# A change to a kernel

A Trainium2 kernel in raw Bass. Each change is traced through the code before it is run; then its result is given, and at the end why.

## The inputs

From the reference program:

~~~python
kernel_name = 'mk_seq_preln_d1_jaxref_r4_1765f0'
~~~

The reference program's inputs, by name, type and shape:

~~~text
L0_attn_sequence_output: float32 [2, 4096, 256]
L0_attn_Wq: float32 [256, 256]
L0_attn_bq: float32 [256]
L0_attn_Wk: float32 [256, 256]
L0_attn_bk: float32 [256]
L0_attn_Wv: float32 [256, 256]
L0_attn_bv: float32 [256]
L0_ffn_bn_gamma: float32 [256]
L0_ffn_bn_beta: float32 [256]
L0_ffn_w_q: float32 [2048, 256]
L0_ffn_keys_p: float32 [8, 64, 2, 128]
L0_ffn_down: float32 [16384, 256]
L0_ffn_up: float32 [16384, 256]
~~~

## The kernel

This version passes the check below. Parts that the changes do not touch are left out, as marked.

~~~python
import concourse.bass as bass
from concourse import mybir
from contextlib import ExitStack
def window_attention_peer_kernel(
    nc: bass.Bass,
    x: bass.AP,
    wq_t: bass.AP,
    bq: bass.AP,
    wk_t: bass.AP,
    bk: bass.AP,
    wv: bass.AP,
    bv: bass.AP,
    gamma: bass.AP,
# ... lines 14 to 20 stand in the diff
    u32 = mybir.dt.uint32
    ALU = mybir.AluOpType
    ACT = mybir.ActivationFunctionType
    AX = mybir.AxisListType
    P = 128
    NB, S, H = x.shape
    HC = H // P
    W = 2
    QS = P - 2 * W
    STEPS = (S - P) // QS + 1
# ... lines 31 to 34 left out
    NH = 8
    K = 8
    NK = keys_t.shape[2]
# ... lines 38 to 43 stand in the diff
            return ctx.enter_context(nc.sbuf_tensor(name, shape, dt))
        def sem(name):
            return ctx.enter_context(nc.semaphore(name))
        x_s = x.rearrange("b s d -> s b d")
        x2_d = nc.dram_tensor("x2_scratch", (NB, S, H), f32, kind="Internal").ap()
        ln2_d = nc.dram_tensor("ln2_scratch", (NB, S, H), f32, kind="Internal").ap()
        x2_s = x2_d.rearrange("b s d -> s b d")
        ln2_s = ln2_d.rearrange("b s d -> s b d")
        x2_t = x2_d.rearrange("b s d -> (b s) d")
# ... lines 53 to 76 stand in the diff
            for d in dims:
# ... lines 78 to 91 stand in the diff
        xr = [shared(NB, H) for _ in range(2)]
        ln = shared(NB, H)
        lnT = shared(HC, NB, P)
        gT = shared(HC, NB * P)
# ... lines 96 to 110 left out
        nmax = sb("nmax", [P, NB])
        rsum = [sb(f"rsum{i}", [P, NB]) for i in range(2)]
# ... lines 113 to 137 stand in the diff
        ps_v = [bank[3][:, 0:H + 1], bank[2][:, 0:H + 1]]
        ps_s = bank[4][:, 0:NB * P].rearrange("p (b t) -> p b t", b=NB)
        ps_pt = bank[5][:, 0:NB * P].rearrange("p (b t) -> p b t", b=NB)
        ps_o = bank[6][:, :].rearrange("p (b d) -> p b d", b=NB)
        ps_w = bank[7][:, 0:HC * H].rearrange("p (c n) -> p c n", c=HC)
        ps_c = bank[1][:, 0:HC]
        ps_u = bank[3][:, 0:HC]
        ps_bqk = bank[2][:, 0:1]
# ... lines 146 to 154 stand in the diff
        xr_in = [sem(f"xr_in{i}") for i in range(2)]
        x2_out = [sem(f"x2_out{i}") for i in range(2)]
# ... lines 157 to 164 stand in the diff
        mv_set = sem("mv_set")
        xa_seen = sem("xa_seen")
# ... lines 167 to 196 left out
        fold_done = sem("fold_done")
        fold_copied = sem("fold_copied")
        last_step = sem("last_step")
        last_added = sem("last_added")
        stat_done = sem("stat_done")
# ... lines 202 to 209 stand in the diff
        pair_ready = sem("pair_ready")
        best_ready = sem("best_ready")
        besti_ready = sem("besti_ready")
        pos_ready = sem("pos_ready")
# ... lines 214 to 236 stand in the diff
        def wait_apart(eng, s, value):
# ... lines 238 to 248 stand in the diff
        def rounds(eng, first, last, body, regular_from, regular_to):
            for i in range(first, regular_from):
                body(i // 2, i % 2)
            with eng.Fori(regular_from // 2, (regular_to + 1) // 2) as half:
                body(half, 0)
                body(half, 1)
# ... lines 255 to 262 stand in the diff
                for dst, src in ((wqT_sb, wq_t), (wkT_sb, wk_t), (wvu_sb[:, :, 0:H], wv)):
                    sp.dma_start(dst, src.rearrange("(c p) n -> p c n", p=P)).then_inc(weights_in, 16)
# ... lines 265 to 267 left out
                sp.dma_start(bv_sb[:, :], bv.rearrange("(a n) -> a n", a=1).broadcast_to([P, H])).then_inc(weights_in, 16)
            def attention(half, par):
                i = 2 * half + par
                if is_step(i + 2):
                    wait(sp, ln_ready, i + 1)
                    sp.dma_start(xa[par], x_s[bass.ds(QS * (i + 2), P), :, :]).then_inc(xa_in[par], 16)
                if is_step(i - 4):
                    n = i - 4
                    lo, hi = kept_rows(n)
                    wait(sp, ln2_ready, n + 1)
                    sp.dma_start(ln2_s[bass.ds(QS * n + lo, hi - lo), :, :], ln2[par][lo:hi]).then_inc(ln2_out[par], 16)
                if is_step(i - 1):
                    wait(sp, x2_ready, i - 2)
                    sp.dma_start(xr[1 - par], x_s[bass.ds(QS * (i - 1), P), :, :]).then_inc(xr_in[1 - par], 16)
                if is_step(i - 2):
                    n = i - 2
                    lo, hi = kept_rows(n)
                    wait(sp, x2_ready, n + 1)
                    sp.dma_start(x2_s[bass.ds(QS * n + lo, hi - lo), :, :], x2[par][lo:hi]).then_inc(x2_out[par], 16)
            attention(-1, 0)
            weights()
# ... lines 289 to 344 stand in the diff
                i = 2 * half + par
                if is_step(i - 1):
                    xb = xr[1 - par]
                    wait(pool, xr_in[1 - par], 16 * (half + par))
                    g.tensor_tensor(xb, xb, bv_sb[:, :].unsqueeze(1).broadcast_to([P, NB, H]),
                                    ALU.add).then_inc(xb_ready, 1)
# ... lines 351 to 356 left out
                if known(n) and n == 0:
                    g.tensor_tensor(acc_edge[:, 0, 0, :], l2[:, 0:H], l2[:, H:2 * H], ALU.add).then_inc(stats_added, 1)
                    g.tensor_tensor(sq_f, l2, l2, ALU.mult).then_inc(sq_ready, 1)
                    wait(pool, sq_ready, 1)
                    g.tensor_tensor(acc_edge[:, 0, 1, :], sq_f[:, 0:H], sq_f[:, H:2 * H], ALU.add).then_inc(stats_added, 1)
                elif known(n) and n == 1:
                    g.tensor_copy(acc_mid[:, 0, :], l2).then_inc(stats_added, 1)
                    g.tensor_tensor(acc_mid[:, 1, :], l2, l2, ALU.mult).then_inc(stats_added, 1)
                else:
                    wait(pool, stats_added, 2 * n)
                    g.tensor_tensor(sq_f, l2, l2, ALU.mult).then_inc(sq_ready, 1)
                    g.tensor_tensor(acc_mid[:, 0, :], acc_mid[:, 0, :], l2, ALU.add).then_inc(stats_added, 1)
# ... lines 369 to 393 stand in the diff
            pe.wait_ge(const_ready, 1)
# ... lines 395 to 426 left out
            def attention(half, par):
# ... lines 428 to 482 left out
            pe.wait_ge(fold_copied, 2)
            column_sums(lambda s: acc_edge[:, 0, s, :], 0, 0, True, False)
            pe.wait_ge(stats_added, 2 * (STEPS - 2))
# ... lines 486 to 488 left out
            column_sums(lambda s: acc_edge[:, 1, s, :], 2, 0, False, False)
# ... lines 490 to 524 stand in the diff
            def copy_products():
                act.wait_ge(a_done, 1)
                a(a_sb[:, :, :], ps_w, ACT.Copy, scale=SCALE)
                act.wait_ge(weights_done, 1)
                a(c_sb[:, :], ps_c, ACT.Copy, scale=SCALE)
                a(wvu_sb[:, :, H], ps_u, ACT.Copy, scale=SCALE).then_inc(a_ready, 1)
            def copy_fold(n):
                c, u0 = n // 2, NH * (n % 2)
                act.wait_ge(fold_done, n + 1)
                a(fold[:, c, u0 * NK:(u0 + NH) * NK], ps_fold[n][:, :], ACT.Copy).then_inc(fold_copied, 1)
            def attention(half, par):
# ... lines 536 to 553 left out
                if is_step(i + 1):
                    wait(act, s_done, i + 1)
                    wait(act, t_done, i + 2)
                    a(lnT, ps_t, ACT.Copy).then_inc(lnT_ready, 1)
                if is_step(i):
                    wait(act, nmax_ready, i + 1)
                    for b in range(NB):
                        last = a(pr[:, b, :], sm[:, b, :], ACT.Exp, bias=nmax[:, b:b + 1],
                                 accum_out=rsum[par][:, b:b + 1])
                    last.then_inc(p_ready, 1)
            attention(-1, 1)
            copy_products()
# ... lines 566 to 606 stand in the diff
            v.memset(mv[:, :, :], 1.0).then_inc(mv_set, 1)
            dve.wait_ge(mv_set, 1)
            def root(var, y, sa, sb_, count, base, steps, between=()):
                fill = list(between)
                done = [0]
                def then(ins):
# ... lines 613 to 616 left out
                    wait(dve, count, base + done[0])
# ... lines 618 to 639 left out
            def attention(half, par):
                i = 2 * half + par
                fill = []
# ... lines 643 to 694 left out
                if is_step(i):
# ... lines 696 to 699 left out
                    for b in range(NB):
                        last = v.scalar_tensor_tensor(sm[:, b, :], ps_s[:, b, :], vu[par][:, b, H:H + 1],
# ... lines 702 to 749 left out
            count[0] += 10
# ... lines 751 to 783 stand in the diff
                def then(*group):
# ... lines 785 to 851 stand in the diff
    import concourse.bacc as bacc
# ... lines 853 to 864 stand in the diff
    args = [nc.dram_tensor(n, a.shape, mybir.dt.from_np(a.dtype), kind="ExternalInput").ap()
            for n, a in arrays.items()]
    shape = arrays["x"].shape
# ... lines 868 to 871 left out
~~~

## The check

Each version is built for the chip and then run in the instruction-level simulator with its race detector on. The run must end, and the outputs must be finite and agree with the reference within bounds. A version can fail by a data race, a semaphore race, a deadlock, NaN or inf, wrong values, a read of memory that it has not written, or a refusal by the build. The simulator fills memory that was never written with NaN and refuses most reads of bytes that still belong to an earlier tile.

## Change 1, to the kernel above

~~~diff
--- before.py
+++ after.py
@@ -14,7 +14,8 @@
     beta: bass.AP,
     w_query: bass.AP,
     keys_t: bass.AP,
-    table: bass.AP,
+    down_t: bass.AP,
+    up_c: bass.AP,
     out: bass.AP,
 ):
     f32 = mybir.dt.float32
@@ -38,6 +39,14 @@
     UNITS = 2 * NH
     TOKENS = NB * S
     TILES = TOKENS // P
+    GT = 2 * P
+    GROUPS = TOKENS // GT
+    SEL = NH * K
+    CH = NK * NK // P
+    HK = NK // 2
+    ST = 16
+    CS, PS = CH // ST, P // ST
+    TS = ST // 2
     ctx = ExitStack()
     with ctx:
         def sb(name, shape, dt=f32):
@@ -53,24 +62,27 @@
         ln2_t = ln2_d.rearrange("b s d -> (b s) d")
         out_t = out.rearrange("b s d -> (b s) d")
         ident = sb("ident", [P, P])
-        half_ident = sb("half_ident", [P, P])
         band = sb("band", [P, P])
         valid = sb("valid", [P, 3])
         iota8 = sb("iota8", [P, K])
+        iota_rows = sb("iota_rows", [P, P])
+        iota_cols = sb("iota_cols", [P, 2, HK])
         ones = sb("ones", [P, P])
-        a_sb = sb("a_sb", [P, HC, H])
         c_sb = sb("c_sb", [P, HC])
-        wvu_sb = sb("wvu_sb", [P, HC, H + 1])
         bqk = sb("bqk", [P, HC])
         bqk_sb = sb("bqk_sb", [P, 1])
         bq_sb = sb("bq_sb", [P, HC])
         bk_sb = sb("bk_sb", [P, HC])
-        bv_sb = sb("bv_sb", [P, H])
         gamma_sb = sb("gamma_sb", [P, HC])
         beta_sb = sb("beta_sb", [P, HC])
         fold = sb("fold", [P, HC, UNITS * NK])
-        rows = sb("rows", [P, NH, K, 2 * H])
-        flat = rows[:, :, :, :].rearrange("p a b c -> p (a b c)")
+        arena = sb("arena", [P, 4, CH * H])
+        down = arena[:, 0, :].rearrange("p (k c e) -> p k c e", k=HC, c=CH)
+        up = arena[:, 1, :].rearrange("p (c d) -> p c d", c=CH)
+        gates = [arena[:, 2 + i, :].rearrange("p (c t) -> p c t", c=CH) for i in range(2)]
+        wquery_sb = arena[:, 1, 0:UNITS * H].rearrange("p (u d) -> p u d", u=UNITS)
+        keys_sb = arena[:, 1, UNITS * H:UNITS * (H + NK)].rearrange("p (u k) -> p u k", u=UNITS)
+        flat = arena[:, 2:4, :].rearrange("p a b -> p (a b)")
         spot = [0]
         def shared(*dims):
             n = 1
@@ -78,14 +90,15 @@
                 n *= d
             v = flat[:, spot[0]:spot[0] + n]
             spot[0] += n
-            assert spot[0] <= NH * K * 2 * H
+            assert spot[0] <= 2 * CH * H
             names = "abcd"[:len(dims)]
             if len(dims) == 1:
                 return v
             return v.rearrange(f"p ({' '.join(names)}) -> p {' '.join(names)}",
                                **{c: d for c, d in zip(names, dims)})
-        wquery_sb = shared(UNITS, H)
-        keys_sb = shared(UNITS, NK)
+        a_sb = shared(HC, H)
+        wvu_sb = shared(HC, H + 1)
+        bv_sb = shared(H)
         wqT_sb = shared(HC, H)
         wkT_sb = shared(HC, H)
         xa = [shared(NB, H) for _ in range(2)]
@@ -113,25 +126,27 @@
         rcp = sb("rcp", [P, NB])
         bs = sb("bs", [P, 9, HC])
         mean, ex2, msq, bvar, inv, bs_a, bs_b, factor, shift = (bs[:, n, :] for n in range(9))
-        lnb = [sb(f"lnb{i}", [P, H]) for i in range(2)]
-        xres = [sb(f"xres{i}", [P, H]) for i in range(2)]
+        lnb = [sb(f"lnb{i}", [P, 2, H]) for i in range(2)]
+        lnr = sb("lnr", [P, 2, H])
         lnbT = sb("lnbT", [P, HC, P])
+        lnT2 = [sb(f"lnT2{i}", [P, HC, GT]) for i in range(2)]
+        xres = [sb(f"xres{i}", [P, 2, H]) for i in range(2)]
         top = sb("top", [P, UNITS, K])
         topi = sb("topi", [P, UNITS, K], u32)
         pair = sb("pair", [P, NH, K * K])
         best = sb("best", [P, NH, K])
-        besti = sb("besti", [P, NH * K], u32)
-        pos = sb("pos", [P, 2, NH * K], u32)
-        hot = sb("hot", [P, 2, NH * K, K])
-        hotv = sb("hotv", [P, 2, NH * K, K])
-        part = sb("part", [P, 2, NH * K])
-        idx = [sb(f"idx{i}", [P, NH * K], u32) for i in range(2)]
-        tanh = [sb(f"tanh{i}", [P, NH * K]) for i in range(2)]
-        hid = [sb(f"hid{i}", [P, NH * K]) for i in range(2)]
-        gel = [sb(f"gel{i}", [P, NH * K]) for i in range(2)]
-        coef = [sb(f"coef{i}", [P, NH * K]) for i in range(2)]
-        diag = [sb(f"diag{i}", [P, K, P]) for i in range(2)]
-        outb = [sb(f"outb{i}", [P, H]) for i in range(2)]
+        besti = sb("besti", [P, SEL], u32)
+        pos = sb("pos", [P, 2, SEL], u32)
+        hot = sb("hot", [P, 2, SEL, K])
+        part = sb("part", [P, 2, SEL])
+        upper = sb("upper", [P, SEL])
+        codes = sb("codes", [P, 3, 2, SEL])
+        codesT = [sb(f"codesT{i}", [P, 3, P // 2]) for i in range(2)]
+        rows_hot = [sb(f"rows_hot{i}", [P, PS, P]) for i in range(2)]
+        cols_hot = [sb(f"cols_hot{i}", [P, PS, 2 * HK]) for i in range(2)]
+        cols_gate = [sb(f"cols_gate{i}", [P, PS, 2 * HK]) for i in range(2)]
+        gel = [sb(f"gel{i}", [P, CS, GT]) for i in range(2)]
+        wgt = [sb(f"wgt{i}", [P, CS, GT]) for i in range(2)]
         bank = [ctx.enter_context(nc.psum_tensor(f"bank{i}", [P, 512], f32)) for i in range(8)]
         ps_t = bank[0][:, :].rearrange("p (c b t) -> p c b t", c=HC, b=NB)
         ps_g = bank[1][:, :].rearrange("p (m t) -> p m t", m=HC)
@@ -146,9 +161,11 @@
         ps_fold = [bank[7], bank[7], bank[1], bank[3]]
         ps_stat = [[bank[2], bank[4]], [bank[5], bank[7]]]
         ps_bt = bank[0][:, 0:HC * P].rearrange("p (c t) -> p c t", c=HC)
+        ps_ct = bank[0][:, 0:3 * P].rearrange("p (a t) -> p a t", a=3)
         ps_sim = [bank[1], bank[2]]
-        ps_ln = [bank[6][:, 0:H], bank[3][:, 0:H]]
-        ps_y = [bank[4][:, 0:H], bank[5][:, 0:H]]
+        ps_hid = [bank[3], bank[4]]
+        ps_gate = [bank[5], bank[6]]
+        ps_y = bank[7][:, :].rearrange("p (u d) -> p u d", u=2)
         weights_in = sem("weights_in")
         fold_in = sem("fold_in")
         xa_in = [sem(f"xa_in{i}") for i in range(2)]
@@ -157,8 +174,9 @@
         ln2_out = [sem(f"ln2_out{i}") for i in range(2)]
         lnb_in = [sem(f"lnb_in{i}") for i in range(2)]
         xres_in = [sem(f"xres_in{i}") for i in range(2)]
-        rows_in = [sem(f"rows_in{h}") for h in range(NH)]
-        tail_in = [sem(f"tail_in{i}") for i in range(2)]
+        lnr_in = sem("lnr_in")
+        down_in = sem("down_in")
+        up_in = sem("up_in")
         out_done = [sem(f"out_done{i}") for i in range(2)]
         const_step = sem("const_step")
         const_ready = sem("const_ready")
@@ -202,8 +220,7 @@
         bs_step = sem("bs_step")
         norm_ready = sem("norm_ready")
         bt_done = sem("bt_done")
-        lnbT_ready = sem("lnbT_ready")
-        psln_ready = sem("psln_ready")
+        bt_read = sem("bt_read")
         sim_done = sem("sim_done")
         top_ready = sem("top_ready")
         topi_ready = sem("topi_ready")
@@ -214,23 +231,29 @@
         hot_ready = sem("hot_ready")
         hotv_ready = sem("hotv_ready")
         part_ready = sem("part_ready")
-        idx_ready = sem("idx_ready")
-        early_step = sem("early_step")
-        early_ready = sem("early_ready")
+        upper_ready = sem("upper_ready")
+        codes_ready = sem("codes_ready")
         tanh_ready = sem("tanh_ready")
-        hid_ready = sem("hid_ready")
+        ct_done = sem("ct_done")
+        ct_read = sem("ct_read")
+        rt_done = sem("rt_done")
+        rt_read = sem("rt_read")
+        hits_ready = sem("hits_ready")
+        cols_ready = sem("cols_ready")
+        gate_done = sem("gate_done")
+        gate_read = sem("gate_read")
+        hid_done = sem("hid_done")
         gel_ready = sem("gel_ready")
-        coef_ready = sem("coef_ready")
-        diag_ready = sem("diag_ready")
-        rows_used = sem("rows_used")
-        outb_ready = sem("outb_ready")
+        wgt_ready = sem("wgt_ready")
+        y_done = sem("y_done")
+        y_added = sem("y_added")
         block = ctx.enter_context(nc.Block())
         def known(i):
             return isinstance(i, int)
         def is_step(i):
             return not known(i) or 0 <= i < STEPS
-        def is_tile(t):
-            return not known(t) or 0 <= t < TILES
+        def is_group(g):
+            return not known(g) or 0 <= g < GROUPS
         def wait(eng, s, value):
             if not known(value) or value > 0:
                 eng.wait_ge(s, value)
@@ -238,11 +261,6 @@
             if not known(value) or value > 0:
                 eng.wait_ge(s, value)
                 eng.nop(nofuse=True)
-        def parts(t):
-            last = known(t) and t == TILES - 1
-            whole = range(K)
-            cut = [whole[0:4], whole[4:6], whole[6:8]] if last else [whole]
-            return [(h, whole) for h in range(NH - 1)] + [(NH - 1, ks) for ks in cut]
         def kept_rows(n):
             edge = known(n)
             return (0 if edge and n == 0 else W), (P if edge and n == STEPS - 1 else P - W)
@@ -255,8 +273,10 @@
             for i in range(regular_to + 1, last + 1):
                 body(i // 2, i % 2)
         A_FROM, A_TO = 4, 29
-        B_FROM, B_TO = 4, 61
-        EARLY = 2
+        CODES_AT = (TS + 1, 1)
+        INPUT_AT = (TS + 3, TS + 5)
+        KEYS_AT, PAIRS_AT, NAMES_AT, TANH_AT = (2, 4), 5, 7, 6
+        B_FROM, B_TO = 2, 27
         @block.sync
         def _(sp):
             def weights():
@@ -289,56 +309,70 @@
             attention(-1, 1)
             sp.dma_start(wquery_sb, w_query.rearrange("(u p) n -> p u n", p=P)).then_inc(fold_in, 16)
             sp.dma_start(keys_sb, keys_t).then_inc(fold_in, 16)
-            rounds(sp, 0, STEPS + 3, attention, 6, A_TO)
-            def load_tile(half, par):
-                t = 2 * half + par
-                wait(sp, bt_done, t - 1)
-                wait(sp, psln_ready, t - 1)
-                sp.dma_start(lnb[par][:, :], ln2_t[bass.ds(P * t, P), :]).then_inc(lnb_in[par], 16)
-            for par in range(2):
-                sp.wait_ge(ln2_out[par], 16)
-            load_tile(0, 0)
+            for i in range(2):
+                attention(0, i)
+            sp.dma_start(down, down_t.rearrange("(k p) (c e) -> p k c e", p=P, c=CH)).then_inc(down_in, 16)
+            rounds(sp, 2, STEPS + 3, attention, 6, A_TO)
+            def load_choices(g, par):
+                wait(sp, bt_done, 2 * (g - 1))
+                sp.dma_start(lnb[par][:, :, :], ln2_t[bass.ds(GT * g, GT), :].rearrange("(u p) d -> p u d", p=P)
+                             ).then_inc(lnb_in[par], 16)
+            sp.wait_ge(ln2_out[0], 32)
+            sp.wait_ge(ln2_out[1], 16)
+            load_choices(0, 0)
+            sp.wait_ge(fold_done, 4)
+            sp.dma_start(up, up_c.rearrange("(c p) d -> p c d", p=P)).then_inc(up_in, 16)
             for par in range(2):
                 n = (STEPS + 1 - par) // 2
                 sp.wait_ge(x2_out[par], 16 * n)
                 sp.wait_ge(ln2_out[par], 16 * n)
             def experts(half, par):
-                t = 2 * half + par
-                if is_tile(t + 1):
-                    load_tile(half + par, 1 - par)
-                if is_tile(t):
-                    wait(sp, outb_ready, t - 1)
-                    sp.dma_start(xres[par][:, :], x2_t[bass.ds(P * t, P), :]).then_inc(xres_in[par], 16)
-                if is_tile(t - 1):
-                    wait(sp, outb_ready, t)
-                    sp.dma_start(out_t[bass.ds(P * (t - 1), P), :], outb[1 - par][:, :]).then_inc(out_done[1 - par], 16)
-            rounds(sp, 0, TILES, experts, B_FROM, B_TO)
+                r = 2 * half + par
+                if is_group(r + 3) and not (known(r) and r < -2):
+                    load_choices(r + 3, 1 - par)
+                if is_group(r + 2):
+                    wait(sp, rt_done, 2 * (r + 2))
+                    sp.dma_start(lnr[:, :, :], ln2_t[bass.ds(GT * (r + 2), GT), :].rearrange("(u p) d -> p u d", p=P)
+                                 ).then_inc(lnr_in, 16)
+                if is_group(r - 1):
+                    wait(sp, y_added, r)
+                    sp.dma_start(out_t[bass.ds(GT * (r - 1), GT), :].rearrange("(u p) d -> p u d", p=P),
+                                 xres[1 - par][:, :, :]).then_inc(out_done[1 - par], 16)
+                if is_group(r + 1):
+                    wait(sp, out_done[1 - par], 16 * (half + par))
+                    sp.dma_start(xres[1 - par][:, :, :], x2_t[bass.ds(GT * (r + 1), GT), :].rearrange("(u p) d -> p u d", p=P)
+                                 ).then_inc(xres_in[1 - par], 16)
+            rounds(sp, -2, GROUPS, experts, B_FROM, B_TO)
             for par in range(2):
-                sp.wait_ge(out_done[par], 16 * TILES // 2)
+                sp.wait_ge(out_done[par], 16 * GROUPS // 2)
         @block.gpsimd
         def _(pool):
             g = nc.gpsimd
             g.memset(ident[:, :], 0.0).then_inc(const_step, 1)
-            g.memset(half_ident[:, :], 0.0).then_inc(const_step, 1)
             g.memset(band[:, :], 0.0).then_inc(const_step, 1)
             g.memset(valid[:, :], 1.0).then_inc(const_step, 1)
             g.iota(iota8[:, :], [[1, K]], base=0, channel_multiplier=0,
                    allow_small_or_imprecise_dtypes=True).then_inc(const_step, 1)
-            pool.wait_ge(const_step, 5)
+            g.iota(iota_rows[:, :], [[1, P]], base=0, channel_multiplier=0,
+                   allow_small_or_imprecise_dtypes=True).then_inc(const_step, 1)
+            g.iota(iota_cols[0:P // 2, :, :], [[1, 2 * HK]], base=0, channel_multiplier=0,
+                   allow_small_or_imprecise_dtypes=True).then_inc(const_step, 1)
+            pool.wait_ge(const_step, 6)
+            g.iota(iota_cols[P // 2:P, :, :], [[1, 2 * HK]], base=-HK, channel_multiplier=0,
+                   allow_small_or_imprecise_dtypes=True).then_inc(const_step, 1)
+            pool.wait_ge(const_step, 7)
             g.affine_select(out=ident[:, :], in_=ident[:, :], compare_op=ALU.not_equal, fill=1.0,
                             base=0, pattern=[[-1, P]], channel_multiplier=1).then_inc(const_step, 1)
             g.affine_select(out=band[:, :], in_=band[:, :], compare_op=ALU.is_ge, fill=FAR,
                             base=W, pattern=[[-1, P]], channel_multiplier=1).then_inc(const_step, 1)
             g.affine_select(out=valid[:, 0:3:2], in_=valid[:, 0:3:2], compare_op=ALU.is_ge, fill=0.0,
                             base=P - W - 1, pattern=[[0, 2]], channel_multiplier=-1).then_inc(const_step, 1)
-            pool.wait_ge(const_step, 8)
+            pool.wait_ge(const_step, 10)
             g.affine_select(out=band[:, :], in_=band[:, :], compare_op=ALU.is_ge, fill=FAR,
                             base=W, pattern=[[1, P]], channel_multiplier=-1).then_inc(const_step, 1)
             g.affine_select(out=valid[:, 1:3], in_=valid[:, 1:3], compare_op=ALU.is_ge, fill=0.0,
                             base=-W, pattern=[[0, 2]], channel_multiplier=1).then_inc(const_step, 1)
-            g.affine_select(out=half_ident[:, :], in_=half_ident[:, :], compare_op=ALU.not_equal, fill=0.5,
-                            base=0, pattern=[[-1, P]], channel_multiplier=1).then_inc(const_step, 1)
-            pool.wait_ge(const_step, 11)
+            pool.wait_ge(const_step, 12)
             g.memset(ones[:, :], 1.0).then_inc(const_ready, 1)
             pool.wait_ge(weights_in, 16 * 8)
             def attention(half, par):
@@ -369,25 +403,18 @@
                     wait(pool, sq_ready, n)
                     g.tensor_tensor(acc_mid[:, 1, :], acc_mid[:, 1, :], sq_f, ALU.add).then_inc(stats_added, 1)
             rounds(pool, 1, STEPS + 1, attention, 6, A_TO)
-            def gather(half, par):
-                t = 2 * half + par
-                if known(t) and t == 0:
-                    wait_apart(pool, early_ready, 1)
-                else:
-                    wait_apart(pool, idx_ready, t + 1)
-                for h in range(NH):
-                    if known(t) and t == 0 and h == EARLY:
-                        wait_apart(pool, idx_ready, 1)
-                    wait_apart(pool, rows_used, NH * (t - 1) + h + 1)
-                    for k in range(K):
-                        landed = rows_in[h]
-                        if known(t) and t == TILES - 1 and h == NH - 1 and k >= K // 2:
-                            landed = tail_in[(k - K // 2) // 2]
-                        g.indirect_dma_start(
-                            out=rows[:, h, k, :], out_offset=None, in_=table,
-                            in_offset=bass.IndirectOffsetOnAxis(ap=idx[par][:, K * h + k:K * h + k + 1], axis=0),
-                        ).then_inc(landed, 16)
-            rounds(pool, 0, TILES - 1, gather, 4, 61)
+            def build(half, par):
+                r = 2 * half + par
+                if not is_group(r + 1):
+                    return
+                for s_ in range(ST):
+                    q, u, j = ST * (r + 1) + s_, s_ // TS, PS * (s_ % TS)
+                    wait(pool, hits_ready, q + 1)
+                    wait(pool, gate_done, q - 1)
+                    g.tensor_tensor(cols_gate[s_ % 2][:, :, :], cols_hot[s_ % 2][:, :, :],
+                                    codesT[u][:, 2, j:j + PS].unsqueeze(2).broadcast_to([P, PS, 2 * HK]),
+                                    ALU.mult).then_inc(cols_ready, 1)
+            rounds(pool, -1, GROUPS - 2, build, B_FROM, B_TO)
         @block.tensor
         def _(pe):
             mm = nc.tensor.matmul
@@ -490,35 +517,103 @@
             pe.wait_ge(last_added, 2)
             column_sums(lambda s: acc_edge[:, 2, s, :], 1, 0, False, True).then_inc(stat_done, 1)
             fold_keys(3)
-            def add_experts(t, par, j, h, ks):
-                wait(pe, diag_ready, NH * t + j + 1)
-                for k in ks:
-                    last = mm(ps_y[par], diag[j % 2][:, k, :], rows[:, h, k, H:2 * H],
-                              start=(h == 0 and k == 0), stop=(h == NH - 1 and k == K - 1))
-                last.then_inc(rows_used, 1)
+            def choice_input(half, par, u):
+                r = 2 * half + par
+                n = 2 * (r + 2) + u
+                if u == 0:
+                    wait(pe, rt_read, 2 * (r + 1))
+                    if known(r) and r == -1:
+                        pe.wait_ge(ct_read, 1)
+                    wait(pe, lnb_in[par], 16 * (half + 2))
+                else:
+                    wait(pe, ct_read, n - 1)
+                for c in range(HC):
+                    last = nc.tensor.transpose(ps_bt[:, c, :], lnb[par][:, u, c * P:(c + 1) * P], ident[:, :])
+                last.then_inc(bt_done, 1)
+            def choice_scores(n):
+                wait(pe, bt_read, n + 1)
+                wait(pe, topi_ready, UNITS * n)
+                if known(n) and n == 0:
+                    pe.wait_ge(fold_copied, 4)
+                for m in range(2):
+                    for c in range(HC):
+                        last = mm(ps_sim[m][:, :], lnbT[:, c, :], fold[:, c, m * 512:(m + 1) * 512],
+                                  start=(c == 0), stop=(c == HC - 1))
+                    last.then_inc(sim_done, 1)
+            def turn_codes(n):
+                wait(pe, codes_ready, n + 1)
+                wait(pe, tanh_ready, n + 1)
+                wait(pe, bt_read, n + 2 if not known(n) else min(n + 2, TILES))
+                if known(n) and n == TILES - 1:
+                    pe.wait_ge(rt_read, TILES - 2)
+                for a_ in range(3):
+                    last = nc.tensor.transpose(ps_ct[:, a_, :], codes[:, a_, :, :].rearrange("p d s -> p (d s)"), ident[:, :])
+                last.then_inc(ct_done, 1)
+            def product_input(half, par, u):
+                r = 2 * half + par
+                n = 2 * (r + 1) + u
+                if u == 0:
+                    wait(pe, ct_read, n + 3 if not known(n) else min(n + 3, TILES))
+                    wait(pe, lnr_in, 16 * (r + 2))
+                else:
+                    wait(pe, rt_read, n)
+                for c in range(HC):
+                    last = nc.tensor.transpose(ps_bt[:, c, :], lnr[:, u, c * P:(c + 1) * P], ident[:, :])
+                last.then_inc(rt_done, 1)
+            def add_up(r, s_):
+                wait(pe, wgt_ready, ST * r + s_ + 1)
+                if s_ == 0:
+                    wait(pe, y_added, r)
+                    if known(r) and r == 0:
+                        pe.wait_ge(up_in, 16)
+                for c in range(CS):
+                    for u in range(2):
+                        last = mm(ps_y[:, u, :], wgt[s_ % 2][:, c, u * P:(u + 1) * P], up[:, CS * s_ + c, :],
+                                  start=(s_ == 0 and c == 0 and u == 0),
+                                  stop=(s_ == ST - 1 and c == CS - 1 and u == 1))
+                last.then_inc(y_done, 1)
             def experts(half, par):
-                t = 2 * half + par
-                if is_tile(t + 1):
-                    wait(pe, lnbT_ready, t + 1)
-                    wait(pe, lnb_in[1 - par], 16 * (half + 1 + par))
-                    for c in range(HC):
-                        last = nc.tensor.transpose(ps_bt[:, c, :], lnb[1 - par][:, c * P:(c + 1) * P], ident[:, :])
-                    last.then_inc(bt_done, 1)
-                if is_tile(t + 1):
-                    wait(pe, lnbT_ready, t + 2)
-                    wait(pe, topi_ready, UNITS * (t + 1))
-                    if known(t) and t == -1:
-                        pe.wait_ge(fold_copied, 4)
-                    for n in range(2):
-                        for c in range(HC):
-                            last = mm(ps_sim[n][:, :], lnbT[:, c, :], fold[:, c, n * 512:(n + 1) * 512],
-                                      start=(c == 0), stop=(c == HC - 1))
-                        last.then_inc(sim_done, 1)
-                if is_tile(t):
-                    wait(pe, outb_ready, t - 1)
-                    for j, (h, ks) in enumerate(parts(t)):
-                        add_experts(t, par, j, h, ks)
-            rounds(pe, -1, TILES - 1, experts, B_FROM, B_TO)
+                r = 2 * half + par
+                for s_ in range(ST):
+                    u = s_ // TS
+                    if is_group(r + 2) and s_ % TS == 0:
+                        choice_input(half, par, u)
+                    if is_group(r + 2) and s_ % TS == 1:
+                        choice_scores(2 * (r + 2) + u)
+                    if is_group(r + 1) and s_ == CODES_AT[1]:
+                        turn_codes(2 * (r + 1) + 1)
+                    if is_group(r + 2) and s_ == CODES_AT[0]:
+                        turn_codes(2 * (r + 2))
+                    if is_group(r + 1) and s_ in INPUT_AT:
+                        product_input(half, par, INPUT_AT.index(s_))
+                    if is_group(r):
+                        d = ST * r + s_
+                        if s_ == 0:
+                            wait(pe, rt_read, 2 * (r + 1))
+                            if known(r) and r == 0:
+                                pe.wait_ge(down_in, 16)
+                        wait(pe, gel_ready, d - 1)
+                        for c in range(CS):
+                            for k in range(HC):
+                                last = mm(ps_hid[s_ % 2][:, c * GT:(c + 1) * GT], down[:, k, CS * s_ + c, :],
+                                          lnT2[par][:, k, :], start=(k == 0), stop=(k == HC - 1))
+                        last.then_inc(hid_done, 1)
+                    if is_group(r + 1):
+                        q = ST * (r + 1) + s_
+                        wait(pe, hits_ready, q + 1)
+                        wait(pe, cols_ready, q + 1)
+                        wait(pe, gate_read, q - 1)
+                        for j in range(PS):
+                            last = mm(ps_gate[s_ % 2][:, j * 2 * HK:(j + 1) * 2 * HK], rows_hot[s_ % 2][:, j, :],
+                                      cols_gate[s_ % 2][:, j, :], start=True, stop=True)
+                        last.then_inc(gate_done, 1)
+                    if s_ > 0 and is_group(r):
+                        add_up(r, s_ - 1)
+                    if s_ == 0 and is_group(r - 1):
+                        add_up(r - 1, ST - 1)
+                    if known(r) and r == GROUPS:
+                        break
+            rounds(pe, -2, GROUPS, experts, B_FROM, B_TO)
         @block.scalar
         def _(act):
             a = nc.scalar.activation
@@ -566,41 +661,62 @@
             rounds(act, 0, STEPS, attention, A_FROM, A_TO)
             copy_fold(2)
             copy_fold(3)
-            def spread(t, par, j, h, ks):
-                wait(act, rows_used, NH * t + j - 1)
-                wait(act, coef_ready, NH * t + j + 1)
-                for k in ks:
-                    last = a(diag[j % 2][:, k, :], half_ident[:, :], ACT.Copy, scale=coef[par][:, K * h + k:K * h + k + 1])
-                last.then_inc(diag_ready, 1)
             def experts(half, par):
-                t = 2 * half + par
-                if is_tile(t + 1):
-                    wait(act, bt_done, t + 2)
-                    if known(t) and t == -1:
-                        act.wait_ge(norm_ready, 1)
-                    wait(act, sim_done, 2 * (t + 1))
-                    for c in range(HC):
-                        last = a(lnbT[:, c, :], ps_bt[:, c, :], ACT.Identity,
-                                 bias=shift[:, c:c + 1], scale=factor[:, c:c + 1])
-                    last.then_inc(lnbT_ready, 1)
-                    wait(act, hid_ready, NH * t)
-                    wait(act, lnb_in[1 - par], 16 * (half + 1 + par))
-                    a(ps_ln[1 - par], lnb[1 - par][:, :], ACT.Copy).then_inc(psln_ready, 1)
-                if is_tile(t):
-                    for j, (h, ks) in enumerate(parts(t)):
-                        wait(act, hid_ready, NH * t + j + 1)
-                        cols = slice(K * h + ks[0], K * h + ks[-1] + 1)
-                        a(gel[par][:, cols], hid[par][:, cols], ACT.Gelu).then_inc(gel_ready, 1)
-                        spread(t, par, j, h, ks)
-                        if j == 3 and is_tile(t + 1):
-                            choice_gates(t + 1, 1 - par)
-                elif is_tile(t + 1):
-                    choice_gates(t + 1, 1 - par)
-            def choice_gates(n, par):
-                wait(act, best_ready, NH * (n + 1))
-                a(tanh[par][:, :], best[:, :, :].rearrange("p h k -> p (h k)"), ACT.Tanh,
-                  scale=0.5).then_inc(tanh_ready, 1)
-            rounds(act, -1, TILES - 1, experts, B_FROM, B_TO)
+                r = 2 * half + par
+                for s_ in range(ST):
+                    u = s_ // TS
+                    if is_group(r + 2) and s_ % TS == 0:
+                        n = 2 * (r + 2) + u
+                        wait(act, bt_done, n + 1)
+                        if known(n) and n == 0:
+                            act.wait_ge(norm_ready, 1)
+                        wait(act, sim_done, 2 * n)
+                        for c in range(HC):
+                            last = a(lnbT[:, c, :], ps_bt[:, c, :], ACT.Identity,
+                                     bias=shift[:, c:c + 1], scale=factor[:, c:c + 1])
+                        last.then_inc(bt_read, 1)
+                    if is_group(r + 1) and s_ == CODES_AT[1]:
+                        copy_codes(2 * (r + 1) + 1, 1)
+                    if is_group(r + 2) and s_ == CODES_AT[0]:
+                        copy_codes(2 * (r + 2), 0)
+                    if is_group(r + 1) and s_ in INPUT_AT:
+                        v_ = INPUT_AT.index(s_)
+                        wait(act, rt_done, 2 * (r + 1) + v_ + 1)
+                        wait(act, hid_done, ST * r)
+                        a(lnT2[1 - par][:, :, v_ * P:(v_ + 1) * P], ps_bt, ACT.Copy).then_inc(rt_read, 1)
+                    if is_group(r):
+                        d = ST * r + s_
+                        wait(act, hid_done, d + 1)
+                        wait(act, wgt_ready, d - 1)
+                        a(gel[s_ % 2][:, :, :].rearrange("p c t -> p (c t)"), ps_hid[s_ % 2][:, :],
+                          ACT.Gelu).then_inc(gel_ready, 1)
+                    if is_group(r + 1):
+                        q, j = ST * (r + 1) + s_, PS * (s_ % TS)
+                        wait(act, gate_done, q + 1)
+                        if s_ == 0:
+                            wait(act, wgt_ready, ST * r)
+                            if known(r) and r == -1:
+                                act.wait_ge(lnr_in, 16)
+                        grid = gates[1 - par].rearrange("p c (u h j) -> p u j h c", u=2, h=2)
+                        a(grid[:, u, j:j + PS, :, :],
+                          ps_gate[s_ % 2][:, :].rearrange("p (j h c) -> p j h c", j=PS, h=2), ACT.Copy).then_inc(gate_read, 1)
+                    if is_group(r + 2) and s_ % TS == TANH_AT:
+                        n = 2 * (r + 2) + u
+                        wait(act, best_ready, NH * (n + 1))
+                        wait(act, ct_done, n)
+                        a(codes[:, 2, :, :], best[:, :, :].rearrange("p h k -> p (h k)").unsqueeze(1).broadcast_to([P, 2, SEL]),
+                          ACT.Tanh, scale=0.5).then_inc(tanh_ready, 1)
+            def copy_codes(n, u):
+                wait(act, ct_done, n + 1)
+                wait(act, hits_ready, TS * (n - 1))
+                wait(act, cols_ready, TS * (n - 1))
+                hp = P // 2
+                for h in range(2):
+                    side = slice(h * hp, (h + 1) * hp)
+                    a(codesT[u][side, 0:2, :], ps_ct[side, 0:2, side], ACT.Copy)
+                    last = a(codesT[u][side, 2, :], ps_ct[side, 2, side], ACT.Identity, bias=1.0)
+                last.then_inc(ct_read, 1)
+            rounds(act, -2, GROUPS - 1, experts, B_FROM, B_TO)
         @block.vector
         def _(dve):
             v = nc.vector
@@ -751,33 +867,12 @@
             then(v.tensor_tensor(factor, inv, gamma_sb[:, :], ALU.mult))
             then(v.tensor_tensor(msq, mean, factor, ALU.mult))
             v.tensor_tensor(shift, beta_sb[:, :], msq, ALU.subtract).then_inc(norm_ready, 1)
-            def dots(t, half, par, j, h, ks):
-                if j == 0:
-                    wait(dve, psln_ready, t + 1)
-                if j < NH:
-                    n = K * (t + 1) - (K - len(ks))
-                    wait(dve, rows_in[h], 16 * n)
-                else:
-                    dve.wait_ge(tail_in[j - NH], 32)
-                for k in ks:
-                    last = v.tensor_tensor_reduce(
-                        out=rows[:, h, k, 0:H], in0=rows[:, h, k, 0:H], in1=ps_ln[par], scale=1.0, scalar=0.0,
-                        op0=ALU.mult, op1=ALU.add, accum_out=hid[par][:, K * h + k:K * h + k + 1])
-                last.then_inc(hid_ready, 1)
-            def gate(t, par, j, h, ks):
-                cols = slice(K * h + ks[0], K * h + ks[-1] + 1)
-                wait(dve, gel_ready, NH * t + j + 1)
-                if j == 0:
-                    wait(dve, tanh_ready, t + 1)
-                v.scalar_tensor_tensor(coef[par][:, cols], tanh[par][:, cols], 1.0, gel[par][:, cols],
-                                       ALU.add, ALU.mult).then_inc(coef_ready, 1)
-            def best_keys(n, p, h0=0, h1=NH, done=None):
-                done = p * NH if done is None else done
+            def best_keys(n, p):
                 wait_apart(dve, sim_done, 2 * n + p + 1)
-                for h in range(h0, h1):
+                for h in range(NH):
                     v.max(top[:, p * NH + h, :], ps_sim[p][:, h * NK:(h + 1) * NK]).then_inc(top_ready, 1)
-                wait_apart(dve, top_ready, UNITS * n + done + h1 - h0)
-                for h in range(h0, h1):
+                wait_apart(dve, top_ready, UNITS * n + NH * (p + 1))
+                for h in range(NH):
                     v.max_index(topi[:, p * NH + h, :], top[:, p * NH + h, :],
                                 ps_sim[p][:, h * NK:(h + 1) * NK]).then_inc(topi_ready, 1)
             def own(sem_, value):
@@ -785,67 +880,76 @@
                     group[-1].then_inc(sem_, 1)
                     wait_apart(dve, sem_, value)
                 return then
-            def best_pairs(n, h0, h1, done, pairs, picked):
-                m = h1 - h0
-                first = top[:, h0:h1, :].unsqueeze(3).broadcast_to([P, m, K, K])
-                second = top[:, NH + h0:NH + h1, :].unsqueeze(2).broadcast_to([P, m, K, K])
+            def best_pairs(n):
+                first = top[:, 0:NH, :].unsqueeze(3).broadcast_to([P, NH, K, K])
+                second = top[:, NH:UNITS, :].unsqueeze(2).broadcast_to([P, NH, K, K])
                 wait(dve, tanh_ready, n)
-                pairs(v.tensor_tensor(pair[:, h0:h1, :].rearrange("p h (i j) -> p h i j", i=K), first, second, ALU.add))
-                for h in range(h0, h1):
+                own(pair_ready, n + 1)(v.tensor_tensor(pair[:, :, :].rearrange("p h (i j) -> p h i j", i=K), first, second, ALU.add))
+                for h in range(NH):
                     v.max(best[:, h, :], pair[:, h, :]).then_inc(best_ready, 1)
-                wait_apart(dve, best_ready, NH * n + done + m)
-                picked(*[v.max_index(besti[:, K * h:K * (h + 1)], best[:, h, :], pair[:, h, :]) for h in range(h0, h1)])
-            def name_rows(n, par, h0, h1, topi_count, steps, named):
-                m, c0, c1 = h1 - h0, K * h0, K * h1
-                steps[0](v.tensor_scalar(pos[:, 0, c0:c1], besti[:, c0:c1], 3, None, ALU.logical_shift_right),
-                         v.tensor_scalar(pos[:, 1, c0:c1], besti[:, c0:c1], K - 1, None, ALU.bitwise_and))
-                steps[1](v.tensor_tensor(hot[:, :, c0:c1, :],
-                                         pos[:, :, c0:c1].unsqueeze(3).broadcast_to([P, 2, K * m, K]),
-                                         iota8[:, :].unsqueeze(1).unsqueeze(1).broadcast_to([P, 2, K * m, K]),
-                                         ALU.is_equal))
-                wait(dve, topi_ready, UNITS * n + topi_count)
-                steps[2](*[v.tensor_tensor(hotv[:, s, c0:c1, :].rearrange("p (h k) m -> p h k m", h=m),
-                                           hot[:, s, c0:c1, :].rearrange("p (h k) m -> p h k m", h=m),
-                                           topi[:, s * NH + h0:s * NH + h1, :].unsqueeze(2).broadcast_to([P, m, K, K]),
-                                           ALU.mult) for s in range(2)])
-                steps[3](v.tensor_reduce(part[:, :, c0:c1], hotv[:, :, c0:c1, :], AX.X, ALU.add))
-                v.scalar_tensor_tensor(idx[par][:, c0:c1], part[:, 0, c0:c1], float(NK), part[:, 1, c0:c1],
-                                       ALU.mult, ALU.add).then_inc(named, 1)
-            def first_tile():
-                best_keys(0, 0, 0, EARLY, 0)
-                best_keys(0, 1, 0, EARLY, EARLY)
-                best_pairs(0, 0, EARLY, 0, own(early_step, 1), own(early_step, 2))
-                name_rows(0, 0, 0, EARLY, 2 * EARLY, [own(early_step, n) for n in range(3, 7)], early_ready)
-                best_keys(0, 0, EARLY, NH, 2 * EARLY)
-                best_keys(0, 1, EARLY, NH, EARLY + NH)
-                best_pairs(0, EARLY, NH, EARLY, own(pair_ready, 1), own(besti_ready, 1))
-                name_rows(0, 0, EARLY, NH, UNITS, [own(q, 1) for q in (pos_ready, hot_ready, hotv_ready, part_ready)],
-                          idx_ready)
-            def finish(t, half, par):
-                wait(dve, rows_used, NH * (t + 1) + (len(parts(t)) - NH))
+                wait_apart(dve, best_ready, NH * (n + 1))
+                own(besti_ready, n + 1)(*[v.max_index(besti[:, K * h:K * (h + 1)], best[:, h, :], pair[:, h, :]) for h in range(NH)])
+            def name_experts(n):
+                own(pos_ready, n + 1)(
+                    v.tensor_scalar(pos[:, 0, :], besti[:, :], 3, None, ALU.logical_shift_right),
+                    v.tensor_scalar(pos[:, 1, :], besti[:, :], K - 1, None, ALU.bitwise_and))
+                own(hot_ready, n + 1)(
+                    v.tensor_tensor(hot[:, :, :, :], pos[:, :, :].unsqueeze(3).broadcast_to([P, 2, SEL, K]),
+                                    iota8[:, :].unsqueeze(1).unsqueeze(1).broadcast_to([P, 2, SEL, K]), ALU.is_equal))
+                wait(dve, topi_ready, UNITS * (n + 1))
+                own(hotv_ready, n + 1)(
+                    *[v.tensor_tensor(hot[:, p, :, :].rearrange("p (h k) m -> p h k m", h=NH),
+                                      hot[:, p, :, :].rearrange("p (h k) m -> p h k m", h=NH),
+                                      topi[:, p * NH:(p + 1) * NH, :].unsqueeze(2).broadcast_to([P, NH, K, K]),
+                                      ALU.mult) for p in range(2)])
+                own(part_ready, n + 1)(v.tensor_reduce(part[:, :, :], hot[:, :, :, :], AX.X, ALU.add))
+                own(upper_ready, n + 1)(v.tensor_scalar(upper[:, :], part[:, 1, :], float(HK), None, ALU.is_ge))
+                wait(dve, ct_done, n)
+                twice = [x_.unsqueeze(1).broadcast_to([P, 2, SEL]) for x_ in (upper[:, :], part[:, 0, :], part[:, 1, :])]
+                v.scalar_tensor_tensor(codes[:, 0, :, :], twice[0], float(NK), twice[1], ALU.mult, ALU.add)
+                v.scalar_tensor_tensor(codes[:, 1, :, :], twice[0], -float(HK), twice[2], ALU.mult, ALU.add).then_inc(codes_ready, 1)
+            def finish(r, half, par):
+                wait(dve, y_done, ST * (r + 1))
                 wait(dve, xres_in[par], 16 * (half + 1))
-                wait(dve, out_done[par], 16 * half)
-                v.tensor_tensor(outb[par][:, :], ps_y[par], xres[par][:, :], ALU.add).then_inc(outb_ready, 1)
+                v.tensor_tensor(xres[par][:, :, :], ps_y, xres[par][:, :, :], ALU.add).then_inc(y_added, 1)
+            def one_hots(q, n, s_):
+                u, j = s_ // TS, PS * (s_ % TS)
+                if s_ % TS == 0:
+                    wait(dve, ct_read, n + 1)
+                wait(dve, gate_done, q - 1)
+                wait(dve, cols_ready, q - 1)
+                for hits, iota, a_ in ((rows_hot, iota_rows[:, :], 0), (cols_hot, iota_cols[:, :, :].rearrange("p h c -> p (h c)"), 1)):
+                    shape = hits[s_ % 2].shape
+                    last = v.tensor_tensor(hits[s_ % 2][:, :, :], iota.unsqueeze(1).broadcast_to(shape),
+                                           codesT[u][:, a_, j:j + PS].unsqueeze(2).broadcast_to(shape), ALU.is_equal)
+                last.then_inc(hits_ready, 1)
             def experts(half, par):
-                t = 2 * half + par
-                n = t + 1
-                for j, (h, ks) in enumerate(parts(t)):
-                    dots(t, half, par, j, h, ks)
-                    gate(t, par, j, h, ks)
-                    if is_tile(n):
-                        if j in (0, 1):
-                            best_keys(n, j)
-                        if j == 2:
-                            best_pairs(n, 0, NH, 0, own(pair_ready, n + 1), own(besti_ready, n + 1))
-                        if j == 3:
-                            name_rows(n, 1 - par, 0, NH, UNITS,
-                                      [own(q, n + 1) for q in (pos_ready, hot_ready, hotv_ready, part_ready)], idx_ready)
-                    if j == 4 and is_tile(t - 1):
-                        finish(t - 1, half if par else half - 1, 1 - par)
-                if known(t) and t == TILES - 1:
-                    finish(t, half, par)
-            first_tile()
-            rounds(dve, 0, TILES - 1, experts, B_FROM, B_TO)
+                r = 2 * half + par
+                for s_ in range(ST):
+                    u = s_ // TS
+                    if s_ == 1 and is_group(r - 1):
+                        finish(r - 1, half if par else half - 1, 1 - par)
+                    if is_group(r):
+                        d = ST * r + s_
+                        wait(dve, gel_ready, d + 1)
+                        if s_ == 0:
+                            wait(dve, gate_read, ST * (r + 1))
+                        wait(dve, y_done, d - 1)
+                        v.scalar_tensor_tensor(wgt[s_ % 2][:, :, :], gel[s_ % 2][:, :, :], 0.5,
+                                               gates[par][:, CS * s_:CS * (s_ + 1), :], ALU.mult, ALU.mult).then_inc(wgt_ready, 1)
+                    g, b = (r + 1, s_ + 1) if s_ < ST - 1 else (r + 2, 0)
+                    if is_group(g):
+                        one_hots(ST * g + b, 2 * g + b // TS, b)
+                    if is_group(r + 2):
+                        n = 2 * (r + 2) + u
+                        if s_ % TS in KEYS_AT:
+                            best_keys(n, KEYS_AT.index(s_ % TS))
+                        if s_ % TS == PAIRS_AT:
+                            best_pairs(n)
+                        if s_ % TS == NAMES_AT:
+                            name_experts(n)
+            rounds(dve, -2, GROUPS - 1, experts, B_FROM, B_TO)
+            finish(GROUPS - 1, (GROUPS - 1) // 2, 1)
 def kernel(L0_attn_sequence_output, L0_attn_Wq, L0_attn_bq, L0_attn_Wk, L0_attn_bk, L0_attn_Wv, L0_attn_bv,
            L0_ffn_bn_gamma, L0_ffn_bn_beta, L0_ffn_w_q, L0_ffn_keys_p, L0_ffn_down, L0_ffn_up):
     import numpy as np
@@ -853,12 +957,16 @@
     from concourse.bass_utils import run_bass_kernel_spmd
     keys = np.asarray(L0_ffn_keys_p)
     nh, nk, halves, kd = keys.shape
+    def by_chunk(table):
+        t = np.asarray(table)[:nk * nk].reshape(nk, 2, nk // 2, -1)
+        return t.transpose(2, 1, 0, 3).reshape(nk * nk, -1)
     arrays = {
         "x": L0_attn_sequence_output, "wq_t": np.asarray(L0_attn_Wq).T, "bq": L0_attn_bq, "wk_t": np.asarray(L0_attn_Wk).T, "bk": L0_attn_bk,
         "wv": L0_attn_Wv, "bv": L0_attn_bv, "gamma": L0_ffn_bn_gamma, "beta": L0_ffn_bn_beta,
         "w_query": L0_ffn_w_q,
         "keys_t": keys.transpose(3, 2, 0, 1).reshape(kd, halves * nh, nk),
-        "table": np.concatenate([np.asarray(L0_ffn_down), np.asarray(L0_ffn_up)], axis=1),
+        "down_t": by_chunk(L0_ffn_down).T,
+        "up_c": by_chunk(L0_ffn_up),
     }
     arrays = {n: np.ascontiguousarray(a) for n, a in arrays.items()}
     nc = bacc.Bacc("TRN2", target_bir_lowering=False, num_devices=1)
~~~

### Trace

1. Hunks in order.
- Signature: `table` becomes `down_t` and `up_c`.
- Constants: B_TO was 61 with TILES-1 = 63, and bank 6 holds NB*H = 512. So S=4096, H=256, HC=2, NB=2, NK=64, TILES=64, GROUPS=32, GT=256, SEL=64, CH=32, HK=32, ST=16, CS=2, PS=8, TS=8, STEPS=33.
- SBUF: `rows` becomes `arena` [P,4,8192]. `a_sb`, `wvu_sb`, `bv_sb` move into `flat` (arena slots 2 and 3). New one-hot, code, gate and weight buffers.
- PSUM: bank 0 gains `ps_ct`; 3/4 hid, 5/6 gate, 7 y.
- Semaphores replaced; all five engines get new expert loops; the host reorders the tables.

2. Do the layouts agree? `by_chunk` reshapes to (i, h, c, d) and transposes to (c, h, i, d), so chunk c holds row h*64+i for expert i*64+h*32+c. `codes[:,0]` = upper*64+part0 and `codes[:,1]` = part1-32*upper. These are exactly that row and chunk.

3. The packing of two tokens. `codes` viewed as (d s) is turned, so partitions d*64+s hold selection s; `codesT[u][side]` takes tokens of `side`. `iota_cols` holds 0..63 on partitions 0-63 and -32..31 on 64-127, while column codes are 0..31. Lower partitions match only the h=0 columns and upper ones only h=1. The product [128, (h c)] gives tokens j and 64+j, and `grid` writes t = u*128+h*64+j. The values are tanh+1 times gel times 0.5, which keeps the removed `half_ident` factor. `lnr` is the raw ln2, as the old `ps_ln` copy was.

4. Constants on Pool: six first increments, wait 6; the seventh, wait 7; three selects, wait 10; two more, wait 12; then `const_ready`. The counts agree, and the second iota is covered before `ones`.

5. Space. Old removed buffers come to about 36 KiB and the new ones to about 52 KiB, a growth near 16 KiB; arena equals rows at 128 KiB. The visible post-change sum is about 189 KiB of 208. Lines 96-110 are left out, so the total cannot be formed. The visible `shared` calls take 5890 of 16384 elements; the assert covers the rest.

6. Arena reuse. Slot 0 (`down`) has no other tenant. Slot 1 holds `wquery_sb`/`keys_sb` until PE's last fold; `sp.wait_ge(fold_done, 4)` precedes the `up` load. Slots 2/3: the first gate copy by ACT is at r=-1, s=0. Could an x2 or ln2 store still read `flat`? ACT has `act.wait_ge(lnr_in, 16)`, and SP issues `lnr` only after waiting for every `x2_out` and `ln2_out`. PE and DVE attention precede the gate through `gate_done` and `hits_ready`. Pool's statistics precede `norm_ready`.

7. First choices load: group 0 needs rows 0..255, from steps 0 (0-125), 1 (126-249) and 2 (250-373). The waits are 32 on parity 0 and 16 on parity 1, which names those three stores. Whether store 4 can overlap store 2 rests on a DVE wait in left-out lines.

8. SP loop. r=-2: lnb[1] for group 1, lnr group 0. r=-1: lnb[0] for group 2 after bt_done 2; lnr group 1 after rt_done 2; xres[0]. r=1: out of group 0 after y_added 1, then xres[0] for group 2 after out_done[0] 16. r=32: out of group 31 from xres[1]. Final counts are 256 on each parity. Every reuse is after the reader's own completion, so no two loads share a semaphore in flight.

9. Bank 0 on PE, per iteration: bt@0, ct odd@1, bt@8, ct even@9, rt@11, rt@13.
- bt@0 waits rt_read 2(r+1), the previous rt. At r=-1 no rt exists, and the added `pe.wait_ge(ct_read, 1)` names ct(0).
- ct odd, n=2r+3, waits bt_read n+2, the tile just turned. At n=63 there is none, so rt_read 62 is waited.
- bt@8 waits ct_read 2r+4, the odd one. At r=-2 the predecessor bt(0) was waited by `choice_scores(0)`.
- ct even waits bt_read 2r+6; rt0 waits ct_read 2r+5, capped at 64 for r=30; rt1 waits rt_read for rt0.
All six hold at the first, middle and last trips.

10. Other banks. `ps_sim` is rewritten after topi_ready UNITS*n. `ps_hid` for d waits gel_ready d-1, which covers d-2. `ps_gate` waits gate_read q-1. Bank 7 has one start for two column ranges: the PSUM page of the Trainium skill says first_mm clears bits over the whole bank, and a later matmul without it overwrites where clear, so the u=1 half starts afresh. `wait(pe, y_added, r)` keeps that start behind DVE's read of group r-1. In `ps_hid` the second chunk's start clears bits only after the first chunk's sum has finished.

11. SBUF slots. `codesT[u]` is rewritten for tile n after hits and cols reach 8(n-1), the end of tile n-2. `rows_hot` q waits gate_done q-1; `cols_hot` also waits cols_ready q-1; `cols_gate` waits gate_done q-1; `gel` waits wgt_ready d-1; `wgt` waits y_done d-1. `lnT2[1-par]` waits hid_done 16r. `gates[1-par]` waits wgt_ready 16r. `codes` writers wait ct_done n; `best` waits tanh_ready n.

12. Is there a cycle? At (r,s) PE's gate needs hits made by DVE at (r,s-1). DVE's wgt needs Gelu (r,s), which needs PE's hid (r,s), issued before that gate. DVE's finish at s=1 needs add_up(r-1,15), issued by PE at s=0. PE's add_up(r,0) at s=1 needs that finish, already first in DVE's slot. turn_codes odd at s=1 needs names from (r-1,15); even at 9 needs names from s=7 and tanh from 6. Names at s=7 need ct_done 2r+4, issued at s=1. SP's lnr for r+2 waits on s=13 and is used next iteration. No cycle appears; PE ends at r=32 after add_up(31,15), y_done 512.

13. Loop ends. Fori covers r=2..27, so r+3 is at most 30; 28 onwards are known values. Pool ends at r=30, building group 31. DVE's last finish waits xres_in[1] 256.

14. Operand legality. Pool touches only SBUF. ACT half copies start at partition 64 in both operands. Writes to PSUM are PE's only. The iota's one-dimension pattern covers 64 elements of a [2,32] output; the Trainium skill does not say how the builder treats it. DVE's dependent steps pass through `own` or a direct wait, so each waits on a semaphore, which the VectorE page of the Trainium skill gives as a cure for a same-engine read after write.

15. Forecast: no fault found. The residual risk is hidden space and builder checks. The riskiest access is the first gate write into attention's memory, closed by `act.wait_ge(lnr_in, 16)`. The version should pass.

Verdict before the run: it passes the check (chance of passing: 80 in 100).

### Result

The version passed the check.

## Why change 1 passed

A near version failed with a data race:

~~~text
PsumBankConflict: PSUM bank conflict (core 0): Activation READ(bank0) and the earlier PE WRITE(bank0) both use PSUM bank 0, partitions 0-31, and nothing orders them: the earlier instruction is PE instruction #743 and engine Activation is only synchronized with PE instructions through #741.
Prior Instruction I-1336 :  PE Matmult out=[dt.float32@bank0_set+128:[[512, 128], [1, 128]]] in=[dt.float32@ident_set:[[128, 128], [1, 128]], dt.float32@lnb1_set+128:[[512, 128], [1, 128]]] start_tensor_calc=True stop_tensor_calc=True is_transpose=True tile_size=(128, 128) tile_position=(0, 0)  update:S[bt_done]++1
[cut]
~~~

From that version to this one:

~~~diff
--- before.py
+++ after.py
@@ -523,4 +523,6 @@
                 if u == 0:
                     wait(pe, rt_read, 2 * (r + 1))
+                    if known(r) and r == -1:
+                        pe.wait_ge(ct_read, 1)
                     wait(pe, lnb_in[par], 16 * (half + 2))
                 else:
@@ -543,6 +545,6 @@
                 wait(pe, tanh_ready, n + 1)
                 wait(pe, bt_read, n + 2 if not known(n) else min(n + 2, TILES))
-                if known(n) and n + 2 > TILES - 2:
-                    wait(pe, rt_read, n - 1 - n % 2)
+                if known(n) and n == TILES - 1:
+                    pe.wait_ge(rt_read, TILES - 2)
                 for a_ in range(3):
                     last = nc.tensor.transpose(ps_ct[:, a_, :], codes[:, a_, :, :].rearrange("p d s -> p (d s)"), ident[:, :])
@@ -568,5 +570,6 @@
                     for u in range(2):
                         last = mm(ps_y[:, u, :], wgt[s_ % 2][:, c, u * P:(u + 1) * P], up[:, CS * s_ + c, :],
-                                  start=(s_ == 0 and c == 0), stop=(s_ == ST - 1 and c == CS - 1))
+                                  start=(s_ == 0 and c == 0 and u == 0),
+                                  stop=(s_ == ST - 1 and c == CS - 1 and u == 1))
                 last.then_inc(y_done, 1)
             def experts(half, par):
~~~

Bank 0 is the tightest place: `ps_bt` and `ps_ct` both lie in it, and PE rewrites it each time after Activation must have copied it out.

At a general r, the `u == 0` transposes wait for `rt_read` 2(r+1), which follows the latest `product_input`. At r = -1 that value is 0, `wait` emits nothing, and no `product_input` has run. The bank's last tenant is then `turn_codes(0)` from r = -2, s_ = 9, which Activation reads in `copy_codes(0, 0)`. Only hunk 1's `pe.wait_ge(ct_read, 1)` orders PE behind that read.

The near version lacked it. Its message names a PE transpose from `lnb1` at +128 updating `bt_done`, which is `u == 0`, c = 1 with par = 1, against an Activation read of bank 0. Activation was synchronized only through PE #741, likely the last transpose of `turn_codes(0)`; #743 is likely that of tile 2 at r = -1. The printed part of the message does not name the Activation instruction.

The deciding rule is in the message and on the PSUM page: a TensorE write and a ScalarE access to one bank and quadrant must be ordered. By that page an overlap on the chip raises `PSUM_COLLISION` and can corrupt the read; not run on a chip.

The trace in hindsight. The forecast was right. Step 9 decided it: it walked bank 0's six uses per iteration and named `pe.wait_ge(ct_read, 1)` as the order at r = -1, where no rt exists. Step 15 ranked a different access, the first gate write, as riskiest.

Step 5 is false in "about 36 KiB and the new ones to about 52 KiB": removed buffers come to 26632 bytes, about 26 KiB, and new ones to 43008 bytes, 42 KiB. The growth of 16376 bytes still holds.

Steps 5 and 7 rested partly on left-out lines. The pass settles for the build the doubts over space and the iota pattern.

To carry over. When several producers take turns in one PSUM bank across a software pipeline, list the bank's previous tenant at the first and last trips too, and check that the wait names that tenant's reader and does not vanish at value 0.
